# A change to a kernel

A Trainium2 kernel in raw Bass. Each change is traced through the code before it is run; then its result is given, and at the end why.

## The inputs

From the reference program:

~~~python
kernel_name = 'mk_adaln_ffn_d2_seqx_r4_a8d78d'
~~~

The reference program's inputs, by name, type and shape:

~~~text
x: float32 [8, 512, 256]
itok_B_0_3: int32 [8]
itok_B_0_8: int32 [8]
L0_cond_lora_A: float32 [4, 16, 256]
L0_cond_lora_B: float32 [4, 256, 16]
L0_cond_lang_embed: float32 [4, 256]
L0_ffn_clip_x: float32 [1]
L0_ffn_clip_down: float32 [1]
L0_ffn_w_gate: float32 [704, 256]
L0_ffn_w_up: float32 [704, 256]
L0_ffn_w_down: float32 [256, 704]
L1_cond_W1: float32 [10, 256, 64]
L1_cond_b1: float32 [10, 64]
L1_cond_W2: float32 [10, 64, 256]
L1_cond_b2: float32 [10, 256]
L1_cond_gamma: float32 [10, 256]
L1_cond_beta: float32 [10, 256]
L1_ffn_Wr: float32 [256, 9]
L1_ffn_Wg: float32 [9, 256, 704]
L1_ffn_Wu: float32 [9, 256, 704]
L1_ffn_Wd: float32 [9, 704, 256]
~~~

## The kernel

This version passes the check below. Parts that the changes do not touch are left out, as marked.

~~~python
from contextlib import ExitStack
import concourse.bass as bass
from concourse import mybir
P = 128
T = 4096
H = 256
I = 704
NB = 8
E = 9
REG = T + P
TILES = T * 2 // P + E - 1
DUMMY = E * REG
ROWS = DUMMY + P
PAY = 260
EW = 4 * I + 6 * H
MAGIC = 12582912.0
# ... lines 17 to 20 left out
I32 = mybir.dt.int32
F16 = mybir.dt.float16
AX = mybir.AxisListType.X
AXY = mybir.AxisListType.XY
RMAX = bass.bass_isa.ReduceOp.max
CW = [P] * 5 + [I - 5 * P]
# ... lines 27 to 32 stand in the diff
        self.lists = {k: [] for k in ("pe", "act", "dve", "pool", "sp")}
        self.sems, self.count = {}, {}
        self.seen = {k: {} for k in self.lists}
    def wait(self, eng, marks):
        for name, value in marks:
            if self.seen[eng].get(name, 0) < value:
                self.seen[eng][name] = value
                s = self.sems[name]
                self.lists[eng].append(lambda e, s=s, v=value: e.wait_ge(s, v))
    def put(self, eng, name, waits, build, by=1):
        self.wait(eng, [w for w in waits if w is not None])
        if name is None:
            self.lists[eng].append(build)
            return None
        if name not in self.sems:
            self.sems[name] = self.ctx.enter_context(self.nc.semaphore("s_" + name))
            self.count[name] = 0
        self.count[name] += by
        s = self.sems[name]
        self.lists[eng].append(lambda e: build(e).then_inc(s, by))
        return (name, self.count[name])
    def dma(self, eng, name, waits, build):
        return self.put(eng, name, waits, build, 16)
def build_program(nc, xT, id0, id1, loraA, loraB, emb, clips, wg, wu, wd, W1, b1, W2, b2, gam, bet,
                  Wr, Wg, Wu, Wd, out):
    ctx = ExitStack()
    with ctx:
        q = Queues(nc, ctx)
        put, dma = q.put, q.dma
        Xs = nc.dram_tensor("rows", (ROWS, PAY), F32, kind="Internal").ap()
        big = ctx.enter_context(nc.sbuf_tensor("big", [P, E * EW], F32))
        small = ctx.enter_context(nc.sbuf_tensor("small", [P, 14000], F32))
        ps = ctx.enter_context(nc.psum_tensor("ps", [P, 8, 512], F32))
        psf = ps[:, :, :].rearrange("p a b -> p (a b)")
        bigf = big[:, :]
        bigh = bigf.bitcast(F16)
        def carve(base, at, shape, dt=F32):
            n = 1
            for s in shape:
                n *= s
            words = n if dt not in (BF16, F16) else (n + 1) // 2
            v = base[:, at[0]:at[0] + words]
            at[0] += words
            if dt != F32:
                v = v.bitcast(dt)
            if dt in (BF16, F16):
                v = v[:, 0:n]
            if len(shape) == 2:
                v = v.rearrange("p (a b) -> p a b", a=shape[0])
            if len(shape) == 3:
                v = v.rearrange("p (a b c) -> p a b c", a=shape[0], b=shape[1])
            return v
        a = [0]
        ident = carve(small, a, [P])
# ... lines 87 to 89 left out
        onesb = carve(small, a, [P], BF16)
        D4 = carve(small, a, [4, E])
        RB = carve(small, a, [E])
        base = carve(small, a, [E])
        mhalf = carve(small, a, [2])
        negm = carve(small, a, [1])
        pcol = carve(small, a, [1])
        first_silu = carve(small, a, [2])
        io72 = carve(small, a, [TILES])
        offI = carve(small, a, [TILES], I32)
        rowI = carve(small, a, [TILES], I32)
        turnI = carve(small, a, [TILES], I32)
        rowF = carve(small, a, [TILES])
        slotF = carve(small, a, [TILES])
# ... lines 104 to 106 left out
        sc = carve(small, a, [16])
# ... lines 108 to 111 left out
        hmx = carve(small, a, [NB + 1])
        SD = carve(small, a, [2])
        wd_at = a[0]
        wdT = carve(small, a, [6, H], BF16)
        WrS = carve(small, a, [2, E])
        padT = carve(small, a, [PAY])
        wsum = carve(small, a, [27])
        wsb = carve(small, a, [28], BF16)
        wun = carve(small, a, [27])
        wunx = carve(small, a, [27])
        wsc = carve(small, a, [27])
        key = carve(small, a, [E])
        perm = carve(small, a, [E + 1])
        permI = carve(small, a, [E], I32)
# ... lines 126 to 131 stand in the diff
        AT = carve(small, a, [NB, 32])
        BT = carve(small, a, [NB, H])
        embS = carve(small, a, [NB, 2])
        tT = carve(small, a, [2, 512])
        xq = carve(small, a, [2, 1024], BF16)
        wgT = carve(small, a, [2, 6 * P], BF16)
# ... lines 138 to 140 left out
        assert a[0] <= 14000, a
# ... lines 142 to 144 left out
        W2S = carve(small, a, [3, H])
# ... lines 146 to 148 left out
        hq = carve(big, a7, [2, 6, 256], BF16)
        x1 = carve(big, a7, [3, 512])
        x1T = carve(big, a7, [2, 2, 256])
# ... lines 152 to 160 left out
        lnT = carve(small, a, [2, 512])
# ... lines 162 to 171 left out
        cmp9, hot9 = [carve(small, a, [E, E]) for _ in range(2)]
# ... lines 173 to 175 left out
        hTE = [carve(small, ag, [11, P], F16) for _ in range(2)]
        GE = carve(small, a, [TILES, E])
        GA = carve(small, a, [TILES, E])
        tt9 = [carve(small, a, [E]) for _ in range(7)]
        t72 = [carve(small, a, [TILES]) for _ in range(3)]
        srt9 = carve(small, a, [E, E])
        one_of = carve(small, a, [TILES, E])
        u_at = a[0]
        U = [carve(small, a, [TILES]) for _ in range(3)]
        baseI = carve(small, a, [E], I32)
        assert a[0] <= pay_at
        xs = [carve(small, a, [PAY]) for _ in range(5)]
        xh = [carve(small, a, [2, H], F16) for _ in range(2)]
        xsT = [carve(small, a, [4, P], F16) for _ in range(2)]
        hid = [carve(small, a, [I]) for _ in range(2)]
        hh = [carve(small, a, [2 * I], F16) for _ in range(2)] + [carve(small, [wd_at], [2 * I], F16)]
        yw = [carve(small, a, [H]) for _ in range(3)]
# ... lines 193 to 203 stand in the diff
        stg = stage[:, 0:1536].rearrange("p (c n) -> p c n", c=6)
        stu = stage[:, 1536:3072].rearrange("p (c n) -> p c n", c=6)
        std = bigf[:, 32768:32768 + 1408].rearrange("p (c n) -> p c n", c=2)
        qg = stage[:, 3072:3072 + 768].bitcast(BF16).rearrange("p (c n) -> p c n", c=6)
        qd = stage[:, 0:704].bitcast(BF16).rearrange("p (c n) -> p c n", c=2)
        k0 = put("pool", "const", [], lambda e: e.memset(ident, 0.0))
        put("pool", "const", [], lambda e: e.memset(tri, 0.0))
        put("pool", "const", [], lambda e: e.memset(onesb, 1.0))
        put("pool", "const", [], lambda e: e.memset(onesf, 1.0))
        put("pool", "const", [], lambda e: e.memset(mhalf, -0.5))
        kneg = put("pool", "const", [], lambda e: e.memset(negm, 128.0 - MAGIC))
        k0 = put("pool", "const", [], lambda e: e.memset(padT, 0.0))
        put("pool", "const", [k0], lambda e: e.affine_select(out=ident, in_=ident, compare_op=ALU.not_equal,
            fill=1.0, base=0, pattern=[[-1, P]], channel_multiplier=1))
        put("pool", "const", [], lambda e: e.affine_select(out=tri, in_=tri, compare_op=ALU.is_ge,
            fill=1.0, base=0, pattern=[[-1, P]], channel_multiplier=1))
        put("pool", "const", [], lambda e: e.iota(D4, [[0, 4], [-1, E]], base=E, channel_multiplier=0,
            allow_small_or_imprecise_dtypes=True))
        put("pool", "const", [], lambda e: e.iota(RB, [[REG, E]], base=0, channel_multiplier=0,
            allow_small_or_imprecise_dtypes=True))
        put("pool", "const", [], lambda e: e.iota(base, [[REG, E]], base=0, channel_multiplier=0,
            allow_small_or_imprecise_dtypes=True))
        put("pool", "const", [], lambda e: e.iota(io9, [[1, E]], base=0, channel_multiplier=0,
            allow_small_or_imprecise_dtypes=True))
        put("pool", "const", [], lambda e: e.memset(perm[:, E:E + 1], float(E)))
        put("pool", "const", [], lambda e: e.iota(io72, [[1, TILES]], base=0, channel_multiplier=0,
            allow_small_or_imprecise_dtypes=True))
        put("pool", "const", [], lambda e: e.iota(pcol, [[0, 1]], base=0, channel_multiplier=1,
            allow_small_or_imprecise_dtypes=True))
# ... lines 233 to 238 stand in the diff
        kedge = put("dve", "edge", [], lambda e: e.memset(stu[64:128, 5, :], 1.0))
        hl = {}
        AHEAD = 6
        def slot_in(n):
            k, j = divmod(n, 3)
            o = 3 * EW + n * SLOT if n < AHEAD else 8 * EW + (n % 2) * SLOT
            return raw8[:, 0:PW[j]] if k == E - 1 else bigf[:, o:o + PW[j]]
        def col(v, n):
            return v[:, n:n + 1]
        def halves_out(n):
            k, j = divmod(n, 3)
            w = PW[j] // 2
            o = k * EW + j * I
            hi, lo = bigf[:, o:o + w], bigf[:, o + EW // 2:o + EW // 2 + w]
            return hi.bitcast(F16), lo.bitcast(F16)
        def half_load(n, eng="sp"):
            k, j = divmod(n, 3)
            v, nm = slot_in(n), f"hp{n}" if n < AHEAD else f"hl{n % 2 if k < E - 1 else 2}"
            def load(e):
                x_ = bass.ds(expert(e, eng, k), 1)
                if j < 2:
                    return e.dma_start(v, (Wg, Wu)[j][x_].rearrange("a p n -> p (a n)"))
                s_ = q.sems[nm]
                v3 = v.rearrange("p (c n) -> p c n", c=6)
                e.dma_start(v3[:, 0:5, :], Wd[x_, 0:640].rearrange("a (c p) n -> p (a c) n", p=P)).then_inc(s_, 16)
                e.dma_start(v3[0:64, 5, :], Wd[x_, 640:704].rearrange("a p n -> p (a n)")).then_inc(s_, 16)
                return e.dma_start(v3[64:128, 5, :], Wd[x_, 640:704].rearrange("a p n -> p (a n)"))
            if j == 2:
                if nm not in q.sems:
                    q.sems[nm] = ctx.enter_context(nc.semaphore("s_" + nm))
                    q.count[nm] = 0
                q.count[nm] += 32
            if n < AHEAD:
                free = tk["hq", S - 1]
# ... lines 273 to 280 stand in the diff
                held[eng, k] = e.value_load(permI[0:1, k:k + 1], min_val=0, max_val=E - 1)
            return held[eng, k]
        def half_sum(n, waits=()):
# ... lines 284 to 300 stand in the diff
                hl["x", n] = put("dve", "hsc", [tk["xun"]], lambda e: e.tensor_scalar(col(wunx, n), un, xsc[:, 4:5], None, ALU.mult))
        def half_hi(n):
            hl["hi", n] = put("act", "hhi", [hl["sc", n]], lambda e: e.activation(
                halves_out(n)[0], slot_in(n), ACT.Copy, scale=col(wsc, n)))
        def half_lo(n, part=(0, 1)):
# ... lines 306 to 312 stand in the diff
        def unscale(n):
            k, j = divmod(n, 3)
            src = col(wun if j == 2 else wunx, n)
            t0 = -(-16 * k // 3)
            hl["U", n] = put("dve", "U", [hl["sc", n], hl.get(("x", n)), hl.get(("U", n - 3)), tk["one_of"]], lambda e: e.scalar_tensor_tensor(
                U[j][:, t0:TILES], one_of[:, t0:TILES, k], src, U[j][:, t0:TILES], ALU.mult, ALU.add))
        dma("sp", "ids", [], lambda e: e.dma_start(ids[0:1, 0:8], id0))
        lid = dma("sp", "ids", [], lambda e: e.dma_start(ids[0:1, 8:16], id1))
        def load_w(name, dst, src):
            dma("sp", name, [], lambda e: e.dma_start(dst[:, 0:5, :], src[0:640].rearrange("(c p) h -> p c h", p=P)))
            return dma("sp", name, [], lambda e: e.dma_start(dst[0:64, 5, :], src[640:704]))
        lx = []
        cdone = [None] * NB
        tdone = [None] * NB
        def load_x(b, waits):
            lx.append(dma("sp", f"xin{b % 2}", waits, lambda e: e.dma_start(
                xin[:, b % 2], xT[:, :, 512 * b:512 * b + 512].rearrange("c p n -> p c n"))))
        lora = []
        def load_lora(b):
            def three(e):
                v = e.value_load(ids[0:1, b:b + 1], min_val=0, max_val=3)
                s = q.sems[f"lora{b}"]
                e.dma_start(AT[:, b:b + 1, :], loraA[bass.ds(v, 1)].rearrange("a p k -> p a k")).then_inc(s, 16)
                e.dma_start(BT[0:16, b:b + 1, :], loraB[bass.ds(v, 1)].rearrange("a r d -> r a d")).then_inc(s, 16)
                return e.dma_start(embS[:, b:b + 1, :], emb[bass.ds(v, 1)].rearrange("a p k -> p a k"))
            q.sems[f"lora{b}"] = ctx.enter_context(nc.semaphore(f"s_lora{b}"))
# ... lines 339 to 351 left out
        lg = load_w("wg", stg, wg)
# ... lines 353 to 417 left out
        for i in range(2, NB + 1):
# ... lines 419 to 425 left out
            if i == NB:
                lwr = dma("sp", "wr", [], lambda e: e.dma_start(WrS, Wr))
                lpad = dma("sp", "pad", [k0], lambda e: e.dma_start(out[T:T + P, :], padT[:, 0:H]))
                lpad = dma("sp", "pad", [k0], lambda e: e.dma_start(Xs[DUMMY:DUMMY + P, :], padT))
# ... lines 430 to 432 left out
        def scale(col, parts, mark, n):
# ... lines 434 to 443 left out
        S = 16
        first_done = [pc[NB - 1], tdone[NB - 1], cdone[NB - 1]]
        tk = {}
        def mk(kind, s):
            return tk[kind, s] if s >= 0 else None
        def scattered_rows(b):
            return [tk["sc", b, t] for t in range(4)] if b >= 0 else []
        def load_l1(b):
            def params(e):
                v = e.value_load(ids[0:1, 8 + b:9 + b], min_val=0, max_val=9)
                r, s_ = b % 3, q.sems[f"par{b % 3}"]
                e.dma_start(W1S[:, r:r + 1, :], W1[bass.ds(v, 1)].rearrange("a p k -> p a k")).then_inc(s_, 16)
                e.dma_start(b1S[0:64, r:r + 1, :], b1[bass.ds(v, 1)].rearrange("a p k -> p a k")).then_inc(s_, 16)
                e.dma_start(W2S[0:64, r:r + 1, :], W2[bass.ds(v, 1)].rearrange("a p k -> p a k")).then_inc(s_, 16)
                e.dma_start(W2S[64:65, r, :], b2[bass.ds(v, 1)]).then_inc(s_, 16)
                e.dma_start(gS[:, r, :], gam[bass.ds(v, 1)].partition_broadcast(P)).then_inc(s_, 16)
                return e.dma_start(bS[:, r, :], bet[bass.ds(v, 1)].partition_broadcast(P))
            name = f"par{b % 3}"
            if name not in q.sems:
                q.sems[name] = ctx.enter_context(nc.semaphore("s_" + name))
# ... lines 464 to 476 left out
        def quant_x(b):
            m = put("act", "xm", [kx, cdone[b]], lambda e: e.activation(cT[:, b, :], cT[:, b, :], ACT.Copy, bias=MAGIC,
                                                                       scale=sc[:, 1:2]))
# ... lines 480 to 486 left out
        for b in range(NB):
            for c in range(6):
                w, s = P, n % 4
                first = [kz, cdone[NB - 1], ev, tdone[NB - 1], xqd[b]]
# ... lines 491 to 533 left out
                tk["hq", s] = put("dve", "hq", [m], lambda e: e.tensor_scalar(
                    hq[:, s % 2], hq[:, s % 2], -128.0, None, ALU.max))
            else:
                tk["hq", s] = put("dve", "hq", [tk["hu", s]], lambda e: e.tensor_scalar(
                    hq[:, s % 2], hq[:, s % 2], 255.0, -128.0, ALU.min, ALU.add))
# ... lines 539 to 547 left out
                tk["x1T", s] = put("dve", "x1T", [mk("pd", s), ksd, mk("xk", s), mk("hd", s - 2)], lambda e, k=k: e.scalar_tensor_tensor(
                    x1T[:, s % 2, k, :], ps[:, s % 2, 256 * k:256 * k + 256], SD[:, k:k + 1],
                    xk[:, s % 2, 256 * k:256 * k + 256], ALU.mult, ALU.add))
# ... lines 551 to 599 left out
                tk["aff", s] = put("dve", "aff", [tk["rstd", s], tk["g", s], tk["bsc", b]], lambda e, t=t: e.scalar_tensor_tensor(
                    pv[:, t, 0:H], pv[:, t, 0:H], rstd[:, r, t:t + 1], bS[:, b % 3, :], ALU.mult, ALU.add))
# ... lines 602 to 624 left out
        def tt(name, waits, o, i0, i1, op):
            return put("dve", name, waits, lambda e: e.tensor_tensor(o, i0, i1, op))
        def red(name, waits, o, i0, op):
            return put("dve", name, waits, lambda e: e.tensor_reduce(o, i0, AX, op))
# ... lines 629 to 675 left out
            tk["route", b] = put("dve", "rt", [m4], lambda e: e.tensor_copy(pv[:, :, 258], pk[:, 0:4]))
        def st_scatter(b, half):
            for t in range(2 * half, 2 * half + 2):
                for k in range(2):
                    tk["sc", b, t] = dma("pool", f"sc{b % 4}{t}", [tk["route", b], tk["aff", 2 * b + half], tk["id", 2 * b + half]], lambda e, t=t, k=k:
                        e.indirect_dma_start(out=Xs[:, :], out_offset=bass.IndirectOffsetOnAxis(
                            ap=posI[b % 4][:, k, t:t + 1], axis=0), in_=pay[b % 4][:, t, :], in_offset=None))
                scattered.append(tk["sc", b, t])
# ... lines 684 to 691 left out
        m = put("dve", "xb", [m], lambda e: e.tensor_reduce(xsc[:, 6:7], ps[:, 7, 0:80], AX, ALU.max))
        m = put("dve", "xb", [m], lambda e: e.tensor_scalar(xsc[:, 4:5].bitcast(I32), xsc[:, 6:7].bitcast(I32), EXPO, None, ALU.bitwise_and))
# ... lines 694 to 696 left out
        def bc9(v, inner):
            return v.rearrange("p (a n) -> p a n", a=1).to_broadcast([P, E, E]) if inner else v.rearrange(
                "p (n a) -> p n a", a=1).to_broadcast([P, E, E])
        def st_perm():
            m = tt("pm", [tk["pos", 5]], key, base, RB, ALU.subtract)
            m = put("dve", "pm", [m], lambda e: e.scalar_tensor_tensor(key, key, 16.0, D4[:, 0, :], ALU.mult, ALU.add))
            m = tt("pm", [m], cmp9, bc9(key, True), bc9(key, False), ALU.is_gt)
            m = red("pm", [m], key, cmp9, ALU.add)
            m = tt("pm", [m], hot9, bc9(key, True), bc9(io9, False), ALU.is_equal)
# ... lines 706 to 719 stand in the diff
            if 0 <= rb < NB:
                (st_pos if odd else st_L)(rb)
            at(4, st_pl)
            at(2, st_px)
            at(2, st_hd)
            at(4, st_lnT)
            at(2, st_x1)
            at(2, st_relu)
            at(1, st_down)
            at(2, st_ad)
# ... lines 730 to 737 stand in the diff
                (st_route2 if odd else st_route)(rb)
                if not odd:
# ... lines 740 to 755 stand in the diff
            scattered.clear()
            b = (i - 5) // 2 + 3
# ... lines 758 to 920 stand in the diff
                    f(t - lag)
            def piece(lag, f, *more):
                for n in [n for n, at_ in begin.items() if at_ == t - lag]:
                    f(n, *more)
# ... lines 925 to 937 stand in the diff
            on(1, h_lo)
            on(3, weigh)
# ... lines 940 to 955 stand in the diff
            for f in q.lists["sp"]:
                f(e)
        @block.tensor
        def _(e):
            for f in q.lists["pe"]:
                f(e)
        @block.scalar
        def _(e):
# ... lines 964 to 966 left out
        def _(e):
# ... lines 968 to 970 left out
        def _(e):
            for f in q.lists["pool"]:
                f(e)
def kernel(x, itok_B_0_3, itok_B_0_8, L0_cond_lora_A, L0_cond_lora_B, L0_cond_lang_embed, L0_ffn_clip_x,
# ... lines 975 to 980 left out
    def split(a, k):
# ... lines 982 to 1020 left out
~~~

## The check

Each version is built for the chip and then run in the instruction-level simulator with its race detector on. The run must end, and the outputs must be finite and agree with the reference within bounds. A version can fail by a data race, a semaphore race, a deadlock, NaN or inf, wrong values, a read of memory that it has not written, or a refusal by the build. The simulator fills memory that was never written with NaN and refuses most reads of bytes that still belong to an earlier tile. The race detector takes semaphore waits and drains, with what follows from them, as order. Queue order serves between TensorE's matmuls and transposes, except in the row-tile case below; on another engine it does not order a compute instruction's write after an earlier compute instruction's read, whatever the distance. It also counts as data races, when nothing orders them, two engines on one PSUM bank and 32-partition quadrant, reads included; two matmuls from different row tiles of one tiling mode into one bank and quadrant; and two Pool instructions in which different Q7 cores both read or both write the same 16 partitions, the cores being counted from each operand's start partition. A wait on an engine's compute instruction covers its earlier compute instructions. Most reads of SBUF or PSUM bytes last written under another tensor's name are refused, padding included.

## Change 1, to the kernel above

~~~diff
--- before.py
+++ after.py
@@ -27,6 +27,7 @@
 PW = [2 * I, 2 * I, 6 * H]
 EXPO = 0x7F800000
 SLOT = 6 * H
+SOLO = 5
 class Queues:
     def __init__(self, nc, ctx):
         self.nc, self.ctx = nc, ctx
@@ -126,6 +127,8 @@
         io9 = carve(small, a, [E])
         xsc = carve(small, a, [8])
         spread = carve(small, a, [P])
+        identh = carve(small, a, [P], F16)
+        row5 = carve(small, a, [1])
         common = a[0] = a[0] + -a[0] % 8
         a = [common]
         xin = carve(small, a, [2, 2, 512])
@@ -193,11 +196,24 @@
         wt = [carve(small, a, [4]) for _ in range(9)]
         tok = [carve(small, a, [1], I32) for _ in range(9)]
         hc = [carve(small, a, [4]) for _ in range(4)]
-        identh = carve(small, a, [P], F16)
         a[0] += -a[0] % 8
         hTE.append(carve(small, a, [11, P], F16))
         raw8 = carve(small, a, [SLOT])
         assert a[0] <= 14000, a
+        eb = [3 * EW + 6 * SLOT]
+        hTEe = [carve(big, eb, [11, P], F16) for _ in range(3)]
+        xse = [carve(big, eb, [PAY]) for _ in range(5)]
+        xhe = [carve(big, eb, [2, H], F16) for _ in range(2)]
+        xsTe = [carve(big, eb, [4, P], F16) for _ in range(2)]
+        hide = [carve(big, eb, [I]) for _ in range(2)]
+        hhe = [carve(big, eb, [2 * I], F16) for _ in range(3)]
+        yw_e = [carve(big, eb, [H]) for _ in range(3)]
+        wte = [carve(big, eb, [4]) for _ in range(9)]
+        toke = [carve(big, eb, [1], I32) for _ in range(9)]
+        hce = [carve(big, eb, [4]) for _ in range(4)]
+        assert eb[0] <= 7 * EW + 1536
+        def early(first, later):
+            return lambda t: (first if t < SOLO else later)[t % len(later)]
         hB = bigf[:, 0:8 * 3072].rearrange("p (b c n) -> p b c n", b=8, c=6)
         cT = bigf[:, 8 * 3072:8 * 3072 + 8192].rearrange("p (b c) -> p b c", b=8)
         stage = bigf[:, 8 * EW:8 * EW + 4352]
@@ -233,6 +249,7 @@
         k0 = put("pool", "const", [k0], lambda e: e.iota(padT[:, 259:260].bitcast(I32), [[0, 1]], base=T,
                  channel_multiplier=1))
         kid = put("pool", "const", [k0], lambda e: e.tensor_copy(identb, ident))
+        kidh = put("pool", "const", [], lambda e: e.tensor_copy(identh, ident))
         for z in (wgT, wuT):
             kz = put("dve", "edge", [], lambda e, z=z: e.memset(z[:, :, I:6 * P], 0.0))
         put("dve", "edge", [], lambda e: e.memset(stg[64:128, 5, :], 1.0))
@@ -273,8 +290,8 @@
             elif k < E - 1:
                 free = hl["lo", n - 2] if n >= AHEAD + 2 else None
             else:
-                free = hl["lo", n - 1] if j else tk["rows"]
-            hl["in", n] = dma(eng, nm, [tk["perm"], free], load)
+                free = hl["lo", n - 1] if j else None
+            hl["in", n] = dma(eng, nm, [tk["perm"], free, *(tk["rows"] if k == E - 1 else [])], load)
         held = {}
         def expert(e, eng, k):
             if (eng, k) not in held:
@@ -284,17 +301,19 @@
             m = put("act", "hsum", [hl["in", n], *waits], lambda e: e.activation(
                 halves_out(n)[0], slot_in(n), ACT.Square, accum_out=col(wsum, n)))
             hl["sum", n] = put("act", "hsum", [m], lambda e: e.activation(col(wsb, n), col(wsum, n), ACT.Copy))
-        def half_top(n, bank, waits=()):
-            hl["top", n] = put("pe", "htopp", [hl["sum", n], hl.get(("sc", n - 1)), *waits], lambda e: e.matmul(
-                ps[:, bank, 0:1], onesb, col(wsb, n), start=True, stop=True))
+        def top(n):
+            return ps[:, 7 if n < 3 else 5, 0:1]
+        def half_top(n):
+            hl["top", n] = put("pe", "htopp", [hl["sum", n], hl.get(("sc", n - 1)), tk["lnT", S - 1] if n == 3 else None], lambda e: e.matmul(
+                top(n), onesb, col(wsb, n), start=True, stop=True))
         def pow2(name, waits, top, un, scl):
             m = put("dve", name, waits, lambda e: e.tensor_scalar(un.bitcast(I32), top.bitcast(I32), EXPO, None, ALU.bitwise_and))
             m = put("dve", name, [m], lambda e: e.tensor_scalar(un, un, 2.0 ** -100, 2.0 ** -14, ALU.max, ALU.mult))
             return put("dve", name, [m], lambda e: e.reciprocal(scl, un))
-        def half_scale(n, bank):
+        def half_scale(n):
             un = col(wun, n)
             m = put("dve", "hsc", [hl["top", n]], lambda e: e.tensor_scalar(
-                un.bitcast(I32), ps[:, bank, 0:1].bitcast(I32), 1, EXPO, ALU.logical_shift_right, ALU.bitwise_and))
+                un.bitcast(I32), top(n).bitcast(I32), 1, EXPO, ALU.logical_shift_right, ALU.bitwise_and))
             m = put("dve", "hsc", [m], lambda e: e.tensor_scalar(un, un, 2.0 ** -113, 2.0 ** 49, ALU.max, ALU.mult))
             hl["sc", n] = m = put("dve", "hsc", [m], lambda e: e.reciprocal(col(wsc, n), un))
             if n % 3 < 2:
@@ -306,7 +325,7 @@
             w = PW[n % 3]
             hi, lo = halves_out(n)
             a_, b_ = w * part[0] // 2, w * (part[-1] + 1) // 2
-            hl["lo", n] = m = put("dve", "hlo", [hl["hi", n]], lambda e: e.scalar_tensor_tensor(
+            hl["lo" if part[-1] else "lo0", n] = m = put("dve", "hlo", [hl["hi", n]], lambda e: e.scalar_tensor_tensor(
                 lo[:, a_:b_], slot_in(n)[:, a_:b_], col(wsc, n), hi[:, a_:b_], ALU.mult, ALU.subtract))
             if n % 3 == 2 and part[-1] == 1:
                 hl["lo", n] = put("dve", "hlo", [m], lambda e: e.tensor_copy(lo[64:128, 5 * H:6 * H], hi[64:128, 5 * H:6 * H]))
@@ -706,14 +725,20 @@
             m = tt("pm", [m], cmp9, hot9, bc9(io9, True), ALU.mult)
             m = red("pm", [m], perm[:, 0:E], cmp9, ALU.add)
             tk["perm"] = put("dve", "pm", [m], lambda e: e.tensor_copy(permI, perm[:, 0:E]))
-        for i in range(S + 8):
+        def st_first():
+            m = put("dve", "pm", [tk["perm"]], lambda e: e.tensor_scalar(row5, perm[:, 0:1], float(REG), None, ALU.mult))
+            m = put("dve", "pm", [m], lambda e: e.tensor_scalar(rowF[:, 0:SOLO], io72[:, 0:SOLO], 128.0, row5, ALU.mult, ALU.add))
+            put("dve", "pm", [m], lambda e: e.tensor_copy(rowI[:, 0:SOLO], rowF[:, 0:SOLO]))
+            tk["first"] = put("dve", "pm", [m], lambda e: e.tensor_scalar(slotF[:, 0:SOLO], rowF[:, 0:SOLO], pcol, None, ALU.add))
+        def cond(i):
             def at(lag, f):
                 if 0 <= i - lag < S:
                     f(i - lag)
-            def piece(lag, f, *more):
-                if 0 <= i - 18 - lag < AHEAD:
-                    f(i - 18 - lag, *more)
             rb, odd = divmod(i - 6, 2)
+            for b in range(NB - 1):
+                for half in range(2):
+                    if i == 2 * b + 8 + half:
+                        st_scatter(b, half)
             at(4, st_aff)
             at(2, st_x1T)
             at(1, st_hq)
@@ -730,8 +755,6 @@
             at(4, st_logit)
             at(0, st_hy)
             at(3, st_ln)
-            piece(1, half_scale, 7)
-            piece(1, half_hi)
             if i % 2 == 0 and 2 <= i < 2 * NB + 2:
                 scale_beta(i // 2 - 1)
             if 0 <= rb < NB:
@@ -740,16 +763,10 @@
                     st_rank(rb)
             if i == 17:
                 st_perm()
-                for n in range(AHEAD + 2):
-                    half_load(n)
-            piece(0, lambda n: half_sum(n, [tk["hq", S - 1]]))
-            piece(0, half_top, 7)
-            piece(2, half_lo)
-            for b in range(NB):
-                for half in range(2):
-                    lag = 8 + half if b < 4 else 7 + half if b < NB - 1 else 7
-                    if i == 2 * b + lag:
-                        st_scatter(b, half)
+                st_first()
+            if i == 2 * NB + 5:
+                st_scatter(NB - 1, 0)
+                st_scatter(NB - 1, 1)
             if 2 <= i < S:
                 load_xk(i)
             at(2, st_xst)
@@ -758,163 +775,200 @@
             if i >= 5 and i % 2 == 1 and 3 <= b < NB:
                 load_l1(b)
         last = NB - 1
-        cond_done = [tk["route", last], tk["lg", S - 1], tk["rk", last], tk["ex", last], tk["lnT", S - 1],
-                     tk["aff", S - 1], tk["ad", S - 1]]
-        put("act", "table", cond_done, lambda e: e.activation(first_silu[:, 1:2], pcol, ACT.Silu))
         cnt, nt, cum, step9, one9, tmp, nts = tt9
         e72, r72, d72 = t72
-        m = tt("tb", cond_done, cnt, base, RB, ALU.subtract)
-        mI = put("dve", "tb", [], lambda e: e.tensor_copy(baseI, base))
-        m1_ = put("dve", "tb", [], lambda e: e.memset(one9, 1.0))
-        m = put("dve", "tb", [m], lambda e: e.tensor_scalar(tmp, cnt, 1.0 / 128, 127.0 / 256, ALU.mult, ALU.add))
-        m = put("dve", "tb", [m], lambda e: e.tensor_scalar(nt, tmp, MAGIC, MAGIC, ALU.add, ALU.subtract))
-        mp = tt("tb", [tk["perm"]], step9, perm[:, 1:E + 1], perm[:, 0:E], ALU.subtract)
-        m = tt("tb", [m], srt9, hot9, bc9(nt, True), ALU.mult)
-        m = red("tb", [m], nts, srt9, ALU.add)
-        mp = put("dve", "tb", [mp], lambda e: e.tensor_scalar(step9, step9, float(REG), None, ALU.mult))
-        ma = put("dve", "tb", [m, mp], lambda e: e.scalar_tensor_tensor(step9, nts, -128.0, step9, ALU.mult, ALU.add))
-        m = put("dve", "tb", [m, m1_], lambda e: e.tensor_tensor_scan(cum, one9, nts, 0.0, ALU.mult, ALU.add))
         c72 = cum.rearrange("p (a n) -> p a n", a=1).to_broadcast([P, TILES, E])
         a72 = step9.rearrange("p (a n) -> p a n", a=1).to_broadcast([P, TILES, E])
         i72 = io72.rearrange("p (t a) -> p t a", a=1).to_broadcast([P, TILES, E])
-        m = tt("tb", [m], GE, i72, c72, ALU.is_ge)
-        mr = tt("tb", [m, ma], GA, GE, a72, ALU.mult)
-        mr = red("tb", [mr], r72, GA, ALU.add)
-        mr = put("dve", "tb", [mr], lambda e: e.scalar_tensor_tensor(r72, io72, 128.0, r72, ALU.mult, ALU.add))
-        mo = put("dve", "tb", [tk["perm"]], lambda e: e.tensor_scalar(tmp[:, 0:1], perm[:, 0:1], float(REG), None, ALU.mult))
-        mr = put("dve", "tb", [mr, mo], lambda e: e.tensor_scalar(rowF, r72, tmp[:, 0:1], float(DUMMY), ALU.add, ALU.min))
-        tab_row = put("dve", "tb", [mr], lambda e: e.tensor_copy(rowI, rowF))
-        me = red("tb", [m], e72, GE, ALU.add)
-        put("dve", "tb", [me], lambda e: e.tensor_scalar(d72[:, 0:1], e72[:, 0:1], float(E), None, ALU.is_equal))
-        mf = tt("tb", [], d72[:, 1:TILES], e72[:, 1:TILES], e72[:, 0:TILES - 1], ALU.subtract)
-        mf = put("dve", "tb", [mf], lambda e: e.scalar_tensor_tensor(d72, e72, float(E), d72, ALU.is_equal, ALU.add))
-        me = put("dve", "tb", [mf], lambda e: e.tensor_scalar(e72, e72, float(E - 1), float(2 * EW), ALU.min, ALU.mult))
-        tab = put("dve", "tb", [me], lambda e: e.tensor_copy(offI, e72))
-        ms = put("dve", "tb", [mr], lambda e: e.tensor_scalar(slotF, rowF, pcol, None, ALU.add))
-        mf = put("dve", "tb", [mf], lambda e: e.tensor_copy(turnI, d72))
-        lpads = [lpad]
-        for e_ in range(E):
-            def padded(e, e_=e_):
-                v = e.value_load(baseI[0:1, e_:e_ + 1], min_val=0, max_val=DUMMY - P)
-                return e.dma_start(Xs[bass.ds(v, P), :], padT)
-            lpads.append(dma(("sp", "act")[e_ % 2], f"pad{e_ % 2}", [mI], padded))
-        put("dve", "tu", [m], lambda e: e.tensor_scalar(one_of[:, :, 0:1], GE[:, :, 0:1], -1.0, 1.0, ALU.mult, ALU.add))
-        m = tt("tu", [], one_of[:, :, 1:E - 1], GE[:, :, 0:E - 2], GE[:, :, 1:E - 1], ALU.subtract)
-        put("dve", "tu", [], lambda e: e.tensor_copy(one_of[:, :, E - 1], GE[:, :, E - 2]))
-        tk["one_of"] = put("dve", "tu", [], lambda e: e.memset(small[:, u_at:u_at + 3 * TILES], 0.0))
-        mg = tk["one_of"]
-        half_lo(AHEAD - 2)
-        half_scale(AHEAD - 1, 7)
-        half_hi(AHEAD - 1)
-        half_lo(AHEAD - 1)
-        for n in range(AHEAD):
-            unscale(n)
-        lpads = [lpads[0], *lpads[-2:]]
-        rows_ready = [*lpads, *scattered_rows(last), *scattered_rows(last - 1), *scattered_rows(last - 2), *scattered_rows(last - 3)]
-        out_ready = [*lpads] + [mk("xst", s) for s in range(S - 3, S)]
-        kidh = tk["rows"] = put("dve", "identh", rows_ready, lambda e: e.tensor_copy(identh, ident))
+        rest = slice(SOLO, TILES)
+        def table_counts():
+            cond_done = [tk["route", last], tk["lg", S - 1], tk["rk", last], tk["ex", last], tk["lnT", S - 1],
+                         tk["aff", S - 1], tk["ad", S - 1]]
+            m = tt("tb", cond_done, cnt, base, RB, ALU.subtract)
+            tk["baseI"] = put("dve", "tb", [], lambda e: e.tensor_copy(baseI, base))
+            m1_ = put("dve", "tb", [], lambda e: e.memset(one9, 1.0))
+            m = put("dve", "tb", [m], lambda e: e.tensor_scalar(tmp, cnt, 1.0 / 128, 127.0 / 256, ALU.mult, ALU.add))
+            m = put("dve", "tb", [m], lambda e: e.tensor_scalar(nt, tmp, MAGIC, MAGIC, ALU.add, ALU.subtract))
+            mp = tt("tb", [tk["perm"]], step9, perm[:, 1:E + 1], perm[:, 0:E], ALU.subtract)
+            m = tt("tb", [m], srt9, hot9, bc9(nt, True), ALU.mult)
+            m = red("tb", [m], nts, srt9, ALU.add)
+            mp = put("dve", "tb", [mp], lambda e: e.tensor_scalar(step9, step9, float(REG), None, ALU.mult))
+            tk["step9"] = put("dve", "tb", [m, mp], lambda e: e.scalar_tensor_tensor(step9, nts, -128.0, step9, ALU.mult, ALU.add))
+            tk["cum"] = put("dve", "tb", [m, m1_], lambda e: e.tensor_tensor_scan(cum, one9, nts, 0.0, ALU.mult, ALU.add))
+        def table_rows():
+            tk["GE"] = m = tt("tb", [tk["cum"]], GE, i72, c72, ALU.is_ge)
+            mr = tt("tb", [m, tk["step9"]], GA, GE, a72, ALU.mult)
+            mr = red("tb", [mr], r72, GA, ALU.add)
+            mr = put("dve", "tb", [mr], lambda e: e.scalar_tensor_tensor(r72, io72, 128.0, r72, ALU.mult, ALU.add))
+            mr = put("dve", "tb", [mr], lambda e: e.tensor_scalar(rowF[:, rest], r72[:, rest], row5, float(DUMMY), ALU.add, ALU.min))
+            tk["rowI"] = put("dve", "tb", [mr], lambda e: e.tensor_copy(rowI[:, rest], rowF[:, rest]))
+            tk["slotF"] = put("dve", "tb", [mr], lambda e: e.tensor_scalar(slotF[:, rest], rowF[:, rest], pcol, None, ALU.add))
+        def table_experts():
+            me = red("tb", [tk["GE"]], e72, GE, ALU.add)
+            put("dve", "tb", [me], lambda e: e.tensor_scalar(d72[:, 0:1], e72[:, 0:1], float(E), None, ALU.is_equal))
+            mf = tt("tb", [], d72[:, 1:TILES], e72[:, 1:TILES], e72[:, 0:TILES - 1], ALU.subtract)
+            mf = put("dve", "tb", [mf], lambda e: e.scalar_tensor_tensor(d72, e72, float(E), d72, ALU.is_equal, ALU.add))
+            me = put("dve", "tb", [mf], lambda e: e.tensor_scalar(e72, e72, float(E - 1), float(2 * EW), ALU.min, ALU.mult))
+            tk["offI"] = put("dve", "tb", [me], lambda e: e.tensor_copy(offI, e72))
+            tk["turnI"] = put("dve", "tb", [mf], lambda e: e.tensor_copy(turnI, d72))
+        def table_scales():
+            m = put("dve", "tu", [tk["GE"]], lambda e: e.tensor_scalar(one_of[:, :, 0:1], GE[:, :, 0:1], -1.0, 1.0, ALU.mult, ALU.add))
+            m = tt("tu", [], one_of[:, :, 1:E - 1], GE[:, :, 0:E - 2], GE[:, :, 1:E - 1], ALU.subtract)
+            put("dve", "tu", [], lambda e: e.tensor_copy(one_of[:, :, E - 1], GE[:, :, E - 2]))
+            tk["one_of"] = put("dve", "tu", [], lambda e: e.memset(small[:, u_at:u_at + 3 * TILES], 0.0))
+            for n in range(3):
+                unscale(n)
+        def pads():
+            tk["pads"] = []
+            for e_ in range(E):
+                def padded(e, e_=e_):
+                    v = e.value_load(baseI[0:1, e_:e_ + 1], min_val=0, max_val=DUMMY - P)
+                    return e.dma_start(Xs[bass.ds(v, P), :], padT)
+                tk["pads"].append(dma("sp", f"pad{e_ % 2}", [tk["baseI"]], padded))
+            tk["pads"] = [lpad, *tk["pads"][-2:]]
+            tk["rows"] = [*tk["pads"], *scattered_rows(last), *scattered_rows(last - 1), *scattered_rows(last - 2), *scattered_rows(last - 3)]
+        for i in range(18):
+            cond(i)
+        xs_, xh_, xsT_, hid_, hh_, hTE_ = early(xse, xs), early(xhe, xh), early(xsTe, xsT), early(hide, hid), early(hhe, hh), early(hTEe, hTE)
+        yw_, wt_, tok_, hc_of = early(yw_e, yw), early(wte, wt), early(toke, tok), early(hce, hc)
         def load_rows(t):
             def rows(e):
                 v = e.value_load(rowI[0:1, t:t + 1], min_val=0, max_val=DUMMY)
-                return e.dma_start(xs[t % 5], Xs[bass.ds(v, P), :])
-            tk["xs", t] = dma("sp", f"xs{t % 5}", [tab_row, *rows_ready, mk("xlo", t - 5), mk("wc", t - 5)], rows)
+                return e.dma_start(xs_(t), Xs[bass.ds(v, P), :])
+            if t < SOLO:
+                lb = 4 if t == 0 else 5
+                ready = [tk["first"], tk["hq", S - 1], tk["pd", S - 1]] + [m for b in range(lb - 3, lb + 1) for m in scattered_rows(b)]
+            else:
+                ready = [tk["rowI"], *tk["rows"]] + ([mk("xlo", t - 5), mk("wc", t - 5)] if t >= SOLO + 5 else [])
+            tk["xs", t] = dma("sp", f"xs{t % 5}", ready, rows)
         def x_hi(t):
             tk["xhi", t] = put("act", "xhi", [mk("xs", t), mk("xp", t - 2)], lambda e: e.activation(
-                xh[t % 2][:, 0, :], xs[t % 5][:, 0:H], ACT.Copy))
+                xh_(t)[:, 0, :], xs_(t)[:, 0:H], ACT.Copy))
         def x_lo(t):
             tk["xlo", t] = put("dve", "xlo", [mk("xhi", t), mk("xp", t - 2)], lambda e: e.tensor_tensor(
-                xh[t % 2][:, 1, :], xs[t % 5][:, 0:H], xh[t % 2][:, 0, :], ALU.subtract))
-        psx = ps[:, 6, :].bitcast(F16)
+                xh_(t)[:, 1, :], xs_(t)[:, 0:H], xh_(t)[:, 0, :], ALU.subtract))
+        psx = ps[:, 4, :].bitcast(F16)
         def turn_rows(t):
             for k in range(4):
-                tk["xp", t] = put("pe", "xp", [mk("xlo", t), mk("xhi", t), kidh, mk("xsT", t - 1)], lambda e, k=k: e.transpose(
-                    psx[:, P * k:P * k + P], xh[t % 2][:, k // 2, P * (k % 2):P * (k % 2) + P], identh))
+                tk["xp", t] = put("pe", "xp", [mk("xlo", t), mk("xhi", t), kidh, mk("xsT", t - 1), tk["g", S - 1]], lambda e, k=k: e.transpose(
+                    psx[:, P * k:P * k + P], xh_(t)[:, k // 2, P * (k % 2):P * (k % 2) + P], identh))
         def evac_rows(t):
             tk["xsT", t] = put("dve", "xsT", [mk("xp", t), mk("up", t - 2)], lambda e: e.tensor_copy(
-                xsT[t % 2], psx[:, 0:4 * P].rearrange("p (k n) -> p k n", k=4)))
+                xsT_(t), psx[:, 0:4 * P].rearrange("p (k n) -> p k n", k=4)))
         off = {}
         def converted(t, j):
             return [hl[w, 3 * k + j] for k in range(E) if -(-16 * k // 3) <= t for w in ("hi", "lo")]
         def proj(t, j, free):
             def first(e):
                 off[t] = e.value_load(offI[0:1, t:t + 1], min_val=0, max_val=(E - 1) * 2 * EW)
-            if j == 0:
-                put("pe", None, [tab], first)
+            if j == 0 and t >= SOLO:
+                put("pe", None, [tk["offI"]], first)
+            o = 0 if t < SOLO else None
+            start = [tk["x1T", S - 1], tk["g", S - 2], tk["relu", S - 1]] if t == 0 else []
             for h in range(2):
                 for n, (k, xp, wp) in enumerate([(k, *c) for k in range(2) for c in ((0, 0), (0, 1), (1, 0))]):
-                    m = put("pe", ("gate", "up")[j], [tk["xsT", t], free, *converted(t, j)], lambda e, h=h, k=k, xp=xp, wp=wp, n=n: e.matmul(
-                        ps[:, 2 * j + h, 0:352], xsT[t % 2][:, 2 * xp + k, :],
-                        bigh[:, bass.ds(off[t] + wp * EW + (2 * j + k) * I + 352 * h, 352)], start=(n == 0), stop=(n == 5)))
+                    m = put("pe", ("gate", "up")[j], [tk["xsT", t], free, *start, *converted(t, j)], lambda e, h=h, k=k, xp=xp, wp=wp, n=n: e.matmul(
+                        ps[:, 2 * j + h, 0:352], xsT_(t)[:, 2 * xp + k, :],
+                        bigh[:, bass.ds((off[t] if o is None else o) + wp * EW + (2 * j + k) * I + 352 * h, 352)], start=(n == 0), stop=(n == 5)))
             tk[("gate", "up")[j], t] = m
         def unscaled(t, j):
-            return [hl["U", 3 * k + j] for k in range(E) if -(-16 * k // 3) <= t]
+            return [hl["U", 3 * k + j] for k in range(E) if -(-16 * k // 3) <= t] if t >= SOLO else [hl["sc", j], hl.get(("x", j))]
+        def factor(t, j):
+            return U[j][:, t:t + 1] if t >= SOLO else col(wunx if j < 2 else wun, j)
         def silu(t):
             tk["sg", t] = put("act", "sg", [tk["gate", t], *unscaled(t, 0), mk("hlo", t - 2)], lambda e: e.activation(
-                hid[t % 2].rearrange("p (a n) -> p a n", a=2), ps[:, 0:2, 0:352], ACT.Silu, scale=U[0][:, t:t + 1]))
+                hid_(t).rearrange("p (a n) -> p a n", a=2), ps[:, 0:2, 0:352], ACT.Silu, scale=factor(t, 0)))
         def times(t):
-            v = hid[t % 2].rearrange("p (a n) -> p a n", a=2)
+            v = hid_(t).rearrange("p (a n) -> p a n", a=2)
             tk["hid", t] = put("dve", "hid", [mk("sg", t), mk("up", t), *unscaled(t, 1)],
-                               lambda e: e.scalar_tensor_tensor(v, ps[:, 2:4, 0:352], U[1][:, t:t + 1], v, ALU.mult, ALU.mult))
+                               lambda e: e.scalar_tensor_tensor(v, ps[:, 2:4, 0:352], factor(t, 1), v, ALU.mult, ALU.mult))
         def h_bound(t):
             tk["ha", t] = put("act", "ha", [mk("hid", t), mk("hT", t - 3), mk("w", t - 4)], lambda e: e.activation(
-                hh[t % 3][:, 0:I], hid[t % 2], ACT.Abs, accum_out=hc[t % 4][:, 0:1]))
+                hh_(t)[:, 0:I], hid_(t), ACT.Abs, accum_out=hc_of(t)[:, 0:1]))
         def h_scale(t):
-            c = hc[t % 4]
+            c = hc_of(t)
             tk["hsc2", t] = pow2("hsc2", [mk("ha", t), mk("w", t - 4)], c[:, 0:1], c[:, 1:2], c[:, 2:3])
         def h_hi(t):
             tk["hhi", t] = put("act", "hhi2", [mk("hsc2", t)], lambda e: e.activation(
-                hh[t % 3][:, 0:I], hid[t % 2], ACT.Copy, scale=hc[t % 4][:, 2:3]))
+                hh_(t)[:, 0:I], hid_(t), ACT.Copy, scale=hc_of(t)[:, 2:3]))
         def h_lo(t):
             for o, a_, b_ in ((I, 5 * P, I), (6 * P, 0, 5 * P)):
                 tk["hlo", t] = put("dve", "hlo2", [mk("hhi", t), mk("hT", t - 3)], lambda e, o=o, a_=a_, b_=b_: e.scalar_tensor_tensor(
-                    hh[t % 3][:, o:o + b_ - a_], hid[t % 2][:, a_:b_], hc[t % 4][:, 2:3], hh[t % 3][:, a_:b_],
+                    hh_(t)[:, o:o + b_ - a_], hid_(t)[:, a_:b_], hc_of(t)[:, 2:3], hh_(t)[:, a_:b_],
                     ALU.mult, ALU.subtract))
         def turn_hid(t):
-            tk["hT", t] = dma("sp", f"hT{t % 3}", [tk["hhi", t], tk["hlo", t], mk("dn", t - 3), mg], lambda e: e.dma_start_transpose(
-                out=hTE[t % 3], in_=hh[t % 3]))
+            tk["hT", t] = dma("sp", f"hT{t % 3}", [tk["hhi", t], tk["hlo", t], mk("dn", t - 3), tk["one_of"] if t >= SOLO else None], lambda e: e.dma_start_transpose(
+                out=hTE_(t), in_=hh_(t)))
         def down(t):
             terms = [(P, 5, 1, 5)] + [(P, *x) for c in range(5) for x in ((c, 0, c), (c, 1, c), (6 + c, 0, c))] + [(64, 5, 0, 5)]
             for n, (w, hc_, wp, c) in enumerate(terms):
                 tk["dn", t] = put("pe", "dn", [tk["hT", t], mk("yw", t - 1), *converted(t, 2)], lambda e, n=n, w=w, hc_=hc_, wp=wp, c=c: e.matmul(
-                    ps[:, 7, 0:H], hTE[t % 3][0:w, hc_, :], bigh[0:w, bass.ds(off[t] + wp * EW + 4 * I + H * c, H)],
+                    ps[:, 7, 0:H], hTE_(t)[0:w, hc_, :], bigh[0:w, bass.ds((off[t] if t >= SOLO else 0) + wp * EW + 4 * I + H * c, H)],
                     start=(n == 0), stop=(n == len(terms) - 1)))
         def side(t):
-            x_, w_ = xs[t % 5], wt[t % 9]
-            put("pool", "wc", [tk["xs", t], mk("add", t - 9)], lambda e: e.tensor_copy(tok[t % 9], x_[:, 259:260].bitcast(I32)))
-            m = put("pool", "wc", [mk("yw", t - 9), ms], lambda e: e.tensor_scalar(
+            x_, w_ = xs_(t), wt_(t)
+            put("pool", "wc", [tk["xs", t], mk("add", t - 9)], lambda e: e.tensor_copy(tok_(t), x_[:, 259:260].bitcast(I32)))
+            m = put("pool", "wc", [mk("yw", t - 9), tk["first"] if t < SOLO else tk["slotF"]], lambda e: e.tensor_scalar(
                 w_[:, 0:1], x_[:, 258:259], slotF[:, t:t + 1], 1.0, ALU.is_equal, ALU.subtract))
             put("pool", "wc", [m], lambda e: e.tensor_scalar(w_[:, 1:2], w_[:, 0:1], x_[:, 257:258], None, ALU.mult))
             tk["wc", t] = put("pool", "wc", [m], lambda e: e.tensor_scalar(w_[:, 2:3], w_[:, 0:1], 1.0, x_[:, 256:257], ALU.add, ALU.mult))
         def weigh(t):
-            w_ = wt[t % 9]
+            w_ = wt_(t)
             tk["w", t] = put("pool", "w", [tk["wc", t], mk("hsc2", t)], lambda e: e.tensor_scalar(
-                w_[:, 3:4], w_[:, 2:3], w_[:, 1:2], hc[t % 4][:, 1:2], ALU.subtract, ALU.mult))
+                w_[:, 3:4], w_[:, 2:3], w_[:, 1:2], hc_of(t)[:, 1:2], ALU.subtract, ALU.mult))
+        stored = [tk["xst", s] for s in range(S - 3, S)]
         def finish(t):
             tk["yw", t] = put("dve", "yw", [mk("w", t), tk["dn", t], mk("add", t - 3), *unscaled(t, 2)], lambda e: e.tensor_scalar(
-                yw[t % 3], ps[:, 7, 0:H], wt[t % 9][:, 3:4], U[2][:, t:t + 1], ALU.mult, ALU.mult))
-            if t:
-                put("pool", None, [mf, mk("add", t - 2)], lambda e: after_turn(e, t))
-            tk["add", t] = dma("pool", f"add{t % 2}", [tk["yw", t], *out_ready], lambda e: e.indirect_dma_start(
-                out=out[:, :], out_offset=bass.IndirectOffsetOnAxis(ap=tok[t % 9], axis=0),
-                in_=yw[t % 3], in_offset=None, compute_op=ALU.add))
+                yw_(t), ps[:, 7, 0:H], wt_(t)[:, 3:4], factor(t, 2), ALU.mult, ALU.mult))
+            if t >= SOLO:
+                put("pool", None, [tk["turnI"], mk("add", t - 2)], lambda e: after_turn(e, t))
+            tk["add", t] = dma("pool", f"add{t % 2}", [tk["yw", t], *stored, *(tk["pads"] if t >= SOLO else [mk("add", t - 2)])], lambda e: e.indirect_dma_start(
+                out=out[:, :], out_offset=bass.IndirectOffsetOnAxis(ap=tok_(t), axis=0),
+                in_=yw_(t), in_offset=None, compute_op=ALU.add))
         def after_turn(e, t):
             name, value = tk["add", t - 1]
             v = e.value_load(turnI[0:1, t:t + 1], min_val=0, max_val=E + 1)
             with e.If_ne(e.to_reg(v), 0):
                 e.wait_ge(q.sems[name], value)
-        for t in range(5):
+        for n in range(AHEAD):
+            half_load(n)
+        cond(18)
+        for n in range(2):
+            half_sum(n, [tk["hq", S - 1]])
+        half_top(0)
+        cond(19)
+        half_scale(0)
+        half_hi(0)
+        half_top(1)
+        half_sum(2)
+        half_scale(1)
+        half_hi(1)
+        half_top(2)
+        load_rows(0)
+        half_lo(0)
+        cond(20)
+        half_scale(2)
+        half_hi(2)
+        x_hi(0)
+        half_lo(1)
+        x_lo(0)
+        turn_rows(0)
+        evac_rows(0)
+        for t in range(1, SOLO):
             load_rows(t)
-        for t in range(2):
-            side(t)
-            x_hi(t)
-            x_lo(t)
-            if t == 0:
-                turn_rows(0)
-                evac_rows(0)
-        begin = {n: 2 * (n - AHEAD) for n in range(AHEAD, 3 * E - 3)}
-        begin.update({3 * E - 3: 36, 3 * E - 2: 39, 3 * E - 1: 42})
-        half_load(3 * E - 3)
+        half_lo(2)
+        cond(21)
+        put("act", "table", [tk["ex", last]], lambda e: e.activation(first_silu[:, 1:2], pcol, ACT.Silu))
+        x_hi(1)
+        x_lo(1)
+        side(0)
+        side(1)
+        begin = {3: 0, 4: 1, 5: 2, 6: 3, 7: 4}
+        begin.update({n: 2 * n - 10 for n in range(8, 3 * E - 3)})
+        begin.update({3 * E - 3: 37, 3 * E - 2: 40, 3 * E - 1: 43})
         split = {n for n in begin if n < 3 * E - 3}
+        chunks = [table_counts, table_rows, table_experts, table_scales]
+        load_at = {t: max(t - 5, 2) for t in range(SOLO, TILES)}
         for t in range(TILES + 3):
             def on(lag, f):
                 if 0 <= t - lag < TILES:
@@ -925,13 +979,15 @@
             on(1, times)
             piece(2, lambda n: half_lo(n, (0,) if n in split else (0, 1)))
             piece(3, lambda n: half_lo(n, (1,)) if n in split else None)
+            piece(3, lambda n: half_load(n + 2) if AHEAD <= n and n + 2 < 3 * E - 3 else None)
+            piece(2, lambda n: half_load(n + 1) if 3 * E - 3 <= n < 3 * E - 1 else None)
             on(1, h_bound)
             on(-2, x_hi)
             on(1, h_scale)
             on(1, h_hi)
             on(0, lambda t: proj(t, 0, mk("sg", t - 1)))
             on(0, silu)
-            piece(1, half_top, 5)
+            piece(1, half_top)
             on(-1, turn_rows)
             on(-2, x_lo)
             on(-1, evac_rows)
@@ -940,16 +996,26 @@
             on(3, down)
             on(3, finish)
             on(-2, side)
-            piece(1, half_scale, 5)
+            piece(1, half_scale)
             piece(1, half_hi)
-            piece(1, unscale)
-            piece(0, half_sum, [hl["lo", AHEAD - 1]])
+            piece(0, lambda n: half_sum(n, [hl["lo", AHEAD - 1]] if n >= 9 else []))
             on(0, lambda t: proj(t, 1, mk("hid", t - 1)))
-            piece(3, lambda n: half_load(n + 2) if n + 2 < 3 * E - 3 else None)
-            piece(2, lambda n: half_load(n + 1) if 3 * E - 3 <= n < 3 * E - 1 else None)
-            on(-5, load_rows)
+            if t < len(chunks):
+                chunks[t]()
+            for n in range(3, 3 * E):
+                if max(begin[n] + 1, len(chunks) - 1) == t:
+                    unscale(n)
             on(1, turn_hid)
-        q.wait("sp", [tk["add", TILES - 1], tk["add", TILES - 2], *out_ready])
+            if t == 0:
+                pads()
+                half_load(AHEAD)
+                half_load(AHEAD + 1)
+            for u in range(SOLO, TILES):
+                if load_at[u] == t:
+                    load_rows(u)
+            if t == SOLO:
+                half_load(3 * E - 3)
+        q.wait("sp", [tk["add", TILES - 1], tk["add", TILES - 2], *stored, *tk["pads"]])
         block = ctx.enter_context(nc.Block())
         @block.sync
         def _(e):
~~~

### Trace

1. Hunks in order.
- `SOLO = 5` is new.
- `identh` moves to the common part of `small`, beside the new `row5`.
- A second set of tile buffers is carved in `big` from `3 * EW + 6 * SLOT`.
- `kidh` becomes a Pool copy.
- `half_load` for expert 8 waits on the list `tk["rows"]`. `half_top`/`half_scale` choose bank 7 (n<3) or 5. A `lo0` key appears.
- `st_first` writes entries 0..4 of the tables. The loop body becomes `cond(i)`, with scatters moved.
- The tables split into four chunks, and pads all go to SP.
- Tiles 0..4 use early buffers, offset 0 and direct scales. `psx` moves from bank 6 to bank 4.
- Prologue, `begin`, load times and unscale times change.

2. Space in `big`. EW = 2816+1536 = 4352 and SLOT = 1536, so `eb` starts at 13056+9216 = 22272. Sizes in words: hTEe 2112, xse 1300, xhe 512, xsTe 512, hide 1408, hhe 2112, yw_e 768, wte 36, toke 9, hce 16; sum 8785. The end is 31057, under 32000. In `small`, `identh` leaves the last stage and enters the common one, so the final growth is a few alignment words. The other totals cannot be formed, because their lines are left out.

3. What lived in 22272..31057? hB ends at 24576 and cT at 32768. The start of `a7` is left out. The bound `7 * EW + 1536` fits an `hq` of 1536 words beginning at 7*EW. Early row loads wait on `tk["hq", S - 1]` and `tk["pd", S - 1]`, the last hq write and the mark named for its down product. Every other early buffer is first written behind `xs`, so the same waits carry over. The printed lines show no conflict.

4. Is `identh` ready? Its Pool copy follows `kid`, which waited on `k0`, a mark later than the affine_select of `ident`. PE waits on `kidh`. Ordered.

5. Do tiles 0..4 hold finished rows? `key` is the count after block 5: 6*512*2 = 6144 entries over 9 experts, so the largest has at least 683, above 640. Tile 0 waits through block 4 only. A block adds at most 512 to one expert, so at least 171 rows exist, above 128. `scattered_rows` over blocks 1..4 has one value per `sc{b % 4}{t}`; block 0 lies beneath block 4's value. Tiles 1..4 wait on blocks 2..5, which cover 0 and 1. Later scatters go to higher rows, and pads go at `base`, also above 640. No DRAM overlap.

6. Could block 5's increments on `sc1t` meet the block 1 wait? `pay[b % 4]` is refilled before its next scatter, so the refill must follow the first scatter. `scattered_rows` exists for this, though its use is in left-out lines. No printed line contradicts it.

7. Scatter placement. For block b the call is at i = 2b+8+half; `route` is complete at 2b+7 and `aff` for 2b+half at 2b+4+half. Block 7 goes at i = 21, after `st_route2(7)`. The printed stages end by i = 21, so dropping 22 and 23 loses none of them.

8. `st_first`: row5 = perm[0]*4224, and rowF = 128t + row5, each stage waiting on the former. rowI and slotF entries 0..4 are never rewritten, because the later writes use `rest`. The first expert's offset is 0, so `o = 0` agrees with `offI`. U for these tiles would equal `wunx`/`wun` columns 0..2, as `factor` gives.

9. Prologue keys and cycles. `load_rows(0)` needs first, hq 15, pd 15 and blocks 1..4, all made by cond(17). Tiles 1..4 need block 5, issued in cond(18) and cond(19). DVE and PE pass x_lo(0) and turn_rows(0) before cond(21), and xs 0 depends on nothing from cond(20) or later. No cycle.

10. Semaphore `xs{t % 5}`. Load 5 has no wait on tile 0's readers. Can its increment mix with tile 0's? SP waits on `tk["rowI"]`, a DVE instruction of trip 1, after x_lo(0..3), each behind its row load. That serves loads 5..8. Load 9 shares with 4, whose x_lo(4) is in trip 2. Before load 9 in trip 4, SP has waited in `turn_hid(2)` for hlo(2) of trip 3. The increments are separated. From t = 10 the wait on xlo(t-5) and wc(t-5) returns.

11. Conversion ring. Loads 6 and 7 are issued in trip 0 and summed in trips 3 and 4. Load 8 is built in trip 6 just before its half_sum, since the load piece stands earlier in the body. Load 9 in trip 7, begin 8; load 23 in trip 35, begin 36. Load 24 in trip 5, load 25 in trip 39 with begin 40, load 26 in trip 42 with begin 43. `converted` asks expert 1 from tile 6: n=3 and 4 are complete by trips 3 and 4, n=5 by 5. Expert 2 from 11, expert 5 from 27 (n=15 begins at 20), expert 8 from 43 (n=24 complete at 39). n=26 is complete at 45, and down(43) runs in trip 46. Every key exists.

12. U keys. Chunk 3 unscales 0..2, then 3..5 in trip 3; silu(5) is in trip 5. n=24 goes at 38, n=26 at 44, before finish(43) at 46.

13. Converted weights over early buffers. Expert 5 writes from 21760 in trip 20, over hTEe, xse and most of xhe; experts 6 and 7 cover the rest. Tile 4 ends by trip 7. ACT has since waited on gates after dn(4) and in h_bound(7) on hT(4). DVE's yw(7) waited on add(4), and a DVE mark carries that on. Expert 3 over slots 0..2 waits on `hl["lo", AHEAD - 1]`. Ordered.

14. Output adds. Early tiles wait `stored` and add(t-2); neighbours in one expert have distinct tokens. Later tiles keep `after_turn`, and `tk["pads"]` carries full totals of both pad semaphores and `lpad`. A partial count cannot satisfy them.

15. PSUM. PE on bank 4 waits on `tk["g", S - 1]`, bank 5 on `tk["lnT", S - 1]`. down(0) on bank 7 follows hi/lo 2, hence half_scale(2)'s read. Banks 0..3 wait x1T 15, g 14, relu 15. The Trainium skill's PSUM page makes bank × quadrant the unit; the users in cond(21) are left out, so rank or logit banks cannot be confirmed.

16. Transposes. hTEe starts at 22272, a multiple of 8 words, with stride 704, so each destination is 32-byte aligned as the skill's DMA page asks. The source hhe is at 28116, 16-byte aligned; the page's line does not say whether that reaches the source. All transposes shown are issued from SP.

17. Forecast: a pass. The riskiest new access is the early read of Xs for tile 0 while scatters continue, closed by the counts in step 5 and the `scattered_rows` waits. The remaining risk is a PSUM bank or `big` overlap hidden in left-out lines, which would be a data race.

Verdict before the run: it passes the check (chance of passing: 75 in 100).

### Result

The version failed with a data race.

~~~text
RaceCondition: Single-core race (core 0)
READ(big) without proper synchronization with prior op WRITE(big) which is DVE instruction #1054, but this READ is only synchronized with DVE instructions through #1051.
Prior Instruction I-22725 : DVE TensorScalarPtr wait:S[s_hhi]>=25 out=[dt.float16@big_set+73984:[[78336, 128], [1, 1408]]] in=[dt.float32@small_set+11664:[[14000, 128], [1, 1408]], dt.float32@small_set+2208:[[14000, 128], [1, 1]], dt.float16@big_set+69632:[[78336, 128], [1, 1408]]] op0=AluOpType.mult reverse0=False op1=AluOpType.subtract reverse1=False apply_transpose=False is_tensor_scalar_addr=False is_scalar_tensor_tensor=True is_tensor_tensor_scan=False negate_second_output=False  update:S[s_hlo]++1
Current Instruction I-22726 : DVE TensorScalarPtr out=[dt.float16@big_set+68864:[[78336, 128], [1, 768]]] in=[dt.float32@big_set+37120:[[39168, 128], [1, 768]], dt.float32@small_set+2207:[[14000, 128], [1, 1]], dt.float16@big_set+64512:[[78336, 128], [1, 768]]] op0=AluOpType.mult reverse0=False op1=AluOpType.subtract reverse1=False apply_transpose=False is_tensor_scalar_addr=False is_scalar_tensor_tensor=True is_tensor_tensor_scan=False negate_second_output=False  update:S[s_hlo]++1
~~~

## Trying a fix

The prior instruction writes half-words 73984 to 75391 of `big`, words 36992 to 37695: the low half of piece 24, read from `raw8`. The current one reads words 37120 to 37887: the second half of piece 23's ring slot, which starts at `8 * EW + SLOT` = 36352. Expert 8's output area covers both ring slots. `begin` gives piece 23 trip 36 and piece 24 trip 37, so trip 39 builds the whole `half_lo(24)` by `piece(2, ...)` before `half_lo(23, (1,))` by `piece(3, ...)`. Before the change the starts were 34 and 36. The literal 37 set it off; a mere wait would keep the overwritten input. A repair must start piece 24 at least two trips after piece 23. Pieces 25 and 26 move too, keeping their load spacing.

~~~diff
--- before.py
+++ after.py
@@ -966,5 +966,5 @@
         begin = {3: 0, 4: 1, 5: 2, 6: 3, 7: 4}
         begin.update({n: 2 * n - 10 for n in range(8, 3 * E - 3)})
-        begin.update({3 * E - 3: 37, 3 * E - 2: 40, 3 * E - 1: 43})
+        begin.update({3 * E - 3: 38, 3 * E - 2: 41, 3 * E - 1: 44})
         split = {n for n in begin if n < 3 * E - 3}
         chunks = [table_counts, table_rows, table_experts, table_scales]
~~~

`half_lo(23, (1,))` stays in trip 39, before `half_scale(24)`; `half_hi(24)` waits on that scale and `half_lo(24)` in trip 40 waits on the high half, so the overwrite is ordered after the read. Piece 25 is complete in trip 43 before tile 43's up product, piece 26 in trip 46 before `down(43)`. Every key exists and waits point backwards. The remaining risk is a later fault that the stop hid, which looks small. Chance of passing: 88 in 100.

The patched version passed the check.

The run confirms that starting piece 24 two trips after piece 23 removes the race; the patched version was not run on a chip. The patch cures the fault by putting the read first. It gives up one trip of expert 8's head start. "A repair must start piece 24 at least two trips after piece 23" is false: the lag-3 `half_lo` line could instead stand before the lag-2 one. The order of the lines alone would satisfy the check here: queue order on the vector engine does not order a write after an earlier read, and the wait on `hl["hi", 24]` reaches back only to the scale built in trip 38, but the `tensor_copy` at the end of `half_lo(23, (1,))` waits on `m`, the mark of the read, before `half_lo(24)`. "The literal 37 set it off" tells only half: the literal went from 36 to 37, one trip later, while `2 * n - 10` moved piece 23 from trip 34 to trip 36. The two together cut the distance from two trips to one. Moving pieces 25 and 26 was not tested alone.

## Why change 1 failed

A staged slot must be read before an output laid over it is written; the code's addresses and body order decide it. Before the change, a one-trip gap between the last ring read and expert 8's low half protected it. A chip is harmed: by the Trainium skill's PSUM page the queue is strict FIFO, and by its VectorE page a `tensor_copy` of the tail of a tile just written saw about the last 32 bf16 columns of that write stale, so the low part of expert 7's `Wd` goes wrong.

The trace in hindsight. Step 11 failed. It computed "Load 23 in trip 35, begin 36" and "n=24 complete at 39", but used them only to show that dictionary keys exist. It never placed the second part of n=23 beside n=24, nor compared `8 * EW + (n % 2) * SLOT` with `o = k * EW + j * I` for k=8. The two address lines and the order of the two `half_lo` pieces were printed.

Step 13 checked expert outputs against early buffers and slots 0..2, and said "Ordered", without visiting the two-slot ring under expert 8. Step 17 put the remaining risk in left-out lines, while the fault stood in printed ones.

To carry over. When a schedule change moves the start trips of pieces that reuse a staging ring, lay out by trip and by body order the last read of each slot against every write into the same words, including the final output that is placed over the ring, and name the wait that orders each such write after the read.
